# A change to a kernel

A Trainium2 kernel in Tile for eight cores. Each change is traced through the code before it is run; then its result is given, and at the end why.

## The reference

~~~python
import numpy as np
import jax
import jax.numpy as jnp
def _softmax(x, axis=-1):
    return jax.nn.softmax(x, axis=axis)
def _gelu(x):
    return jax.nn.gelu(x, approximate=True)
def _silu(x):
    return jax.nn.silu(x)
def _sigmoid(x):
    return jax.nn.sigmoid(x)
def _layernorm(x, axis=-1, eps=1e-05):
    m = jnp.mean(x, axis=axis, keepdims=True)
    v = jnp.var(x, axis=axis, keepdims=True)
    return (x - m) / jnp.sqrt(v + eps)
def _scatter_add(tgt, idx, src, axis=0):
    return tgt.at[idx].add(src)
def _segment_sum(src, seg, n):
    return jax.ops.segment_sum(src, seg, n)
kernel_name = 'mk_cond_seq_d1_seqx_r2_b22e02'
def setup_float32(seed: int=0):
    np.random.seed(seed)
    _w = jnp.asarray
    def _rec_inputs():
        import jax
        import jax.numpy as jnp
        _rk = jax.random.key(0)
        x = 1.648e-05 + 1 * jax.random.normal(jax.random.fold_in(_rk, 1), (2, 2048, 576), jnp.float32)
        _lenS = 2048 - jax.random.randint(jax.random.fold_in(_rk, 7), (2,), 0, max(1, 2048 // 4) + 1, jnp.int32)
        _lenS2 = 2048 - jax.random.randint(jax.random.fold_in(_rk, 8), (2,), 0, max(1, 2048 // 4) + 1, jnp.int32)
        cond_1152 = 0.00914911 + 1.00357 * jax.random.normal(jax.random.fold_in(_rk, 11), (2, 576), jnp.float32)
        return (x, cond_1152)
    x, cond_1152 = _rec_inputs()
    def _L0_cond_setup():
        import jax, jax.numpy as jnp
        import numpy as np
        B, L, C = (8, 512, 576)
        H = 16
        D = C // H
        FF = int(C * 4.0)
        EPS = 1e-06
        def _layernorm(x):
            mu = jnp.mean(x, axis=-1, keepdims=True)
            var = jnp.mean(jnp.square(x - mu), axis=-1, keepdims=True)
            return (x - mu) * jax.lax.rsqrt(var + EPS)
        def _modulate(x, shift, scale):
            return x * (1.0 + scale) + shift
        def _attention(h, W_qkv, b_qkv, W_proj, b_proj):
            b, l, c = h.shape
            qkv = h @ W_qkv + b_qkv
            qkv = qkv.reshape(b, l, 3, H, D)
            q, k, v = (qkv[:, :, 0], qkv[:, :, 1], qkv[:, :, 2])
            scale = D ** (-0.5)
            scores = jnp.einsum('blhd,bmhd->bhlm', q * scale, k)
            attn = jax.nn.softmax(scores, axis=-1)
            o = jnp.einsum('bhlm,bmhd->blhd', attn, v).reshape(b, l, c)
            return o @ W_proj + b_proj
        key = jax.random.key(0)
        ks = jax.random.split(key, 12)
        s = 0.02
        return {'x': jax.random.normal(ks[0], (B, L, C), jnp.float32), 'c': jax.random.normal(ks[1], (B, 1, C), jnp.float32), 'W_qkv': jax.random.normal(ks[2], (C, 3 * C), jnp.float32) * s, 'b_qkv': jnp.zeros((3 * C,), jnp.float32), 'W_proj': jax.random.normal(ks[3], (C, C), jnp.float32) * s, 'b_proj': jnp.zeros((C,), jnp.float32), 'W_fc1': jax.random.normal(ks[4], (C, FF), jnp.float32) * s, 'b_fc1': jnp.zeros((FF,), jnp.float32), 'W_fc2': jax.random.normal(ks[5], (FF, C), jnp.float32) * s, 'b_fc2': jnp.zeros((C,), jnp.float32), 'W_ada': jax.random.normal(ks[6], (C, 6 * C), jnp.float32) * s, 'b_ada': jnp.zeros((6 * C,), jnp.float32)}
    _L0_cond_all = _L0_cond_setup()
    _L0_cond_in = {k: v for k, v in _L0_cond_all.items() if k in ('W_qkv', 'b_qkv', 'W_proj', 'b_proj', 'W_fc1', 'b_fc1', 'W_fc2', 'b_fc2', 'W_ada', 'b_ada')}
    del _L0_cond_all
    return {'x': x, 'cond_1152': cond_1152, 'L0_cond_W_qkv': _L0_cond_in['W_qkv'], 'L0_cond_b_qkv': _L0_cond_in['b_qkv'], 'L0_cond_W_proj': _L0_cond_in['W_proj'], 'L0_cond_b_proj': _L0_cond_in['b_proj'], 'L0_cond_W_fc1': _L0_cond_in['W_fc1'], 'L0_cond_b_fc1': _L0_cond_in['b_fc1'], 'L0_cond_W_fc2': _L0_cond_in['W_fc2'], 'L0_cond_b_fc2': _L0_cond_in['b_fc2'], 'L0_cond_W_ada': _L0_cond_in['W_ada'], 'L0_cond_b_ada': _L0_cond_in['b_ada']}
def reference_float32(x, cond_1152, L0_cond_W_qkv, L0_cond_b_qkv, L0_cond_W_proj, L0_cond_b_proj, L0_cond_W_fc1, L0_cond_b_fc1, L0_cond_W_fc2, L0_cond_b_fc2, L0_cond_W_ada, L0_cond_b_ada):
    import jax
    import jax.numpy as jnp
    def _L0_cond_ref(x, c, W_qkv, b_qkv, W_proj, b_proj, W_fc1, b_fc1, W_fc2, b_fc2, W_ada, b_ada):
        import jax, jax.numpy as jnp
        import numpy as np
        B, L, C = (8, 512, 576)
        H = 16
        D = C // H
        FF = int(C * 4.0)
        EPS = 1e-06
        def _layernorm(x):
            mu = jnp.mean(x, axis=-1, keepdims=True)
            var = jnp.mean(jnp.square(x - mu), axis=-1, keepdims=True)
            return (x - mu) * jax.lax.rsqrt(var + EPS)
        def _modulate(x, shift, scale):
            return x * (1.0 + scale) + shift
        def _attention(h, W_qkv, b_qkv, W_proj, b_proj):
            b, l, c = h.shape
            qkv = h @ W_qkv + b_qkv
            qkv = qkv.reshape(b, l, 3, H, D)
            q, k, v = (qkv[:, :, 0], qkv[:, :, 1], qkv[:, :, 2])
            scale = D ** (-0.5)
            scores = jnp.einsum('blhd,bmhd->bhlm', q * scale, k)
            attn = jax.nn.softmax(scores, axis=-1)
            o = jnp.einsum('bhlm,bmhd->blhd', attn, v).reshape(b, l, c)
            return o @ W_proj + b_proj
        ada = jax.nn.silu(c) @ W_ada + b_ada
        shift_msa, scale_msa, gate_msa, shift_mlp, scale_mlp, gate_mlp = jnp.split(ada, 6, axis=-1)
        h = _modulate(_layernorm(x), shift_msa, scale_msa)
        x = x + gate_msa * _attention(h, W_qkv, b_qkv, W_proj, b_proj)
        h = _modulate(_layernorm(x), shift_mlp, scale_mlp)
        mlp = jax.nn.gelu(h @ W_fc1 + b_fc1, approximate=True) @ W_fc2 + b_fc2
        x = x + gate_mlp * mlp
        return x
    x = _L0_cond_ref(x, cond_1152[:, None, :], L0_cond_W_qkv, L0_cond_b_qkv, L0_cond_W_proj, L0_cond_b_proj, L0_cond_W_fc1, L0_cond_b_fc1, L0_cond_W_fc2, L0_cond_b_fc2, L0_cond_W_ada, L0_cond_b_ada)
    return x
_drawn_inputs = setup_float32
def setup_float32(seed=0):
    import zlib
    import numpy as np
    out = dict(_drawn_inputs(seed))
    spreads = {'L0_cond_b_qkv': (0.0, 0.61),
     'L0_cond_b_proj': (0.0, 0.1),
     'L0_cond_b_fc1': (0.0, 0.426),
     'L0_cond_b_fc2': (0.0, 0.271),
     'L0_cond_b_ada': (0.0, 0.1)}
    factors = {}
    for name, (base, spread) in spreads.items():
        noise = np.random.default_rng([zlib.crc32(name.encode()), seed]).standard_normal(out[name].shape)
        drawn = base * np.exp(spread * noise) if base else spread * noise
        out[name] = jnp.asarray(drawn.astype(out[name].dtype))
    for name, factor in factors.items():
        out[name] = (out[name] * factor).astype(out[name].dtype)
    return out
def setup_inputs():
    return {k: jnp.asarray(v).astype(jnp.bfloat16) for k, v in setup_float32(0).items()}
def reference(**inputs):
    out = reference_float32(**{k: v.astype(jnp.float32) for k, v in inputs.items()})
    return jax.tree.map(lambda v: v.astype(jnp.bfloat16), out)
~~~

## The kernel

This version passes the check below.

~~~python
import concourse.bass as bass
import concourse.tile as tile
from concourse import mybir
from concourse.masks import make_identity
from contextlib import ExitStack
BF = mybir.dt.bfloat16
F32 = mybir.dt.float32
ACT = mybir.ActivationFunctionType
ALU = mybir.AluOpType
B, L, C, H, D, FF = 2, 2048, 576, 16, 36, 2304
GROUPS = [list(range(8))]
KT = [(k * 128, min(128, C - k * 128)) for k in range(5)]
NS = 0.513
R = 64
EPS = 1e-6
def input_shard_spec():
    return {
        "x": (("core_a",), None, None),
        "cond_1152": (("core_a",), None),
    }
def kernel(tc, ins, outs):
    with ExitStack() as es:
        es.enter_context(tc.manual_schedule(engines={mybir.EngineType.PE, mybir.EngineType.Pool}))
        _body(tc, es, ins, outs)
class Misc:
    SWITCH = 218.0
    def __init__(self):
        self.tasks = []
        self.done = set()
        self.now = 0.0
        self.open = None
    def add(self, gen, tag=None, chain=None, cost=0.0, front=False):
        t = {"g": gen, "tag": tag, "chain": chain, "ready": 0.0, "cost": cost}
        if front:
            self.tasks.insert(front - 1, t)
        else:
            self.tasks.append(t)
    def left(self):
        return sum(max(0.0, t["cost"]) for t in self.tasks)
    def _pick(self, force):
        if self.open is not None:
            return self.open
        seen = set()
        best = None
        for t in self.tasks:
            if t["chain"] not in seen or t["chain"] is None:
                if t["ready"] <= self.now:
                    return t
                if best is None or t["ready"] < best["ready"]:
                    best = t
            seen.add(t["chain"])
        if force and best is not None:
            self.now = max(self.now, best["ready"])
            return best
        return None
    def step(self, force=False):
        t = self._pick(force)
        if t is None:
            return None
        try:
            v = next(t["g"])
        except StopIteration:
            self.tasks.remove(t)
            if t["tag"]:
                self.done.add(t["tag"])
            self.open = None
            return 0.0
        if isinstance(v, tuple):
            t["ready"] = self.now + v[1]
            self.open = None
            return 0.0
        self.open = t
        t["cost"] -= v
        self.now += v
        return v
    def run(self, budget):
        spent = 0.0
        while spent < budget:
            v = self.step()
            if v is None:
                break
            spent += v
        if spent:
            self.now += self.SWITCH
        return spent
    def need(self, tag):
        while tag not in self.done:
            assert self.step(force=True) is not None
    def drain(self):
        while self.tasks:
            self.step(force=True)
def _body(tc, es, ins, outs):
    nc = tc.nc
    ec = es.enter_context
    x, cond, out = ins["x"], ins["cond_1152"], outs[0]
    w_qkv, b_qkv = ins["L0_cond_W_qkv"], ins["L0_cond_b_qkv"]
    w_proj, b_proj = ins["L0_cond_W_proj"], ins["L0_cond_b_proj"]
    w_fc1, b_fc1 = ins["L0_cond_W_fc1"], ins["L0_cond_b_fc1"]
    w_fc2, b_fc2 = ins["L0_cond_W_fc2"], ins["L0_cond_b_fc2"]
    w_ada, b_ada = ins["L0_cond_W_ada"], ins["L0_cond_b_ada"]
    cp = ec(tc.sbuf_pool(name="const", bufs=1))
    wk = ec(tc.sbuf_pool(name="work", bufs=2))
    ovA = ec(tc.sbuf_pool(name="ovA", bufs=1))
    ovB = ec(tc.sbuf_pool(name="ovB", bufs=1))
    ovX = ec(tc.sbuf_pool(name="ovX", bufs=1))
    psS = ec(tc.psum_pool(name="psS", bufs=2))
    psA = ec(tc.psum_pool(name="psA", bufs=1))
    psM = ec(tc.psum_pool(name="psM", bufs=2))
    def kn_aug(k):
        return 128 if k < 4 else 65
    def load_ktiled(dst, w, b, c0, c1, eng):
        eng.dma_start(out=dst[:, 0:4, :], in_=w[0:512, c0:c1].rearrange("(k p) c -> p k c", p=128))
        eng.dma_start(out=dst[0:64, 4, :], in_=w[512:576, c0:c1])
        eng.dma_start(out=dst[64:65, 4, :], in_=b[c0:c1].rearrange("(o c) -> o c", o=1))
    ET = mybir.EngineType
    start = ExitStack()
    start.enter_context(tc.manual_schedule(engines={ET.PE, ET.Pool, ET.DVE, ET.Activation, ET.SP}))
    ident = cp.tile([128, 128], BF, name="ident")
    make_identity(nc, ident[:])
    crow = cp.tile([1, C], BF, name="crow")
    nc.sync.dma_start(out=crow[:], in_=cond[:, :])
    wadaA = ovA.tile([128, 5, 2, C], BF, name="wadaA", offset=0)
    wadaB = ovB.tile([128, 5, 4, C], BF, name="wadaB", offset=0)
    def ada_w(kn, k, sec, c0, c1):
        return wadaA[0:kn, k, sec, c0:c1] if sec < 2 else wadaB[0:kn, k, sec - 2, c0:c1]
    xT = [cp.tile([128, 5, 512], BF, name=f"xT{rc}") for rc in range(4)]
    xr = [ovX.tile([128, 4, C], BF, name=f"xr{rc}", offset=4608 * rc) for rc in range(4)]
    def load_xr(rc, eng):
        eng.dma_start(out=xr[rc][:], in_=x[0, rc * 512:(rc + 1) * 512, :].rearrange("(t p) c -> p t c", p=128))
    def load_xT(rc, eng):
        rows = slice(rc * 512, (rc + 1) * 512)
        eng.dma_start_transpose(xT[rc][:, 0:4, :], x[0, rows, 0:512])
        eng.dma_start_transpose(xT[rc][:, 4:5, :], x[0, rows, 448:576])
    nc.sync.dma_start(out=xr[0][:, 0:2, :], in_=x[0, 0:256, :].rearrange("(t p) c -> p t c", p=128))
    wA = wadaA[:].rearrange("p k s c -> p k (s c)")
    nc.scalar.dma_start(out=wA[64:65, 4, :], in_=b_ada[0:1152].rearrange("(o c) -> o c", o=1))
    nc.scalar.dma_start(out=wA[0:64, 4, :], in_=w_ada[512:576, 0:1152])
    nc.scalar.dma_start(out=wA[:, 0:4, :], in_=w_ada[0:512, 0:1152].rearrange("(k p) c -> p k c", p=128))
    pid_s = nc.sync.partition_id()
    hg_s = nc.sync.snap(pid_s % 4)
    wraw = ovA.tile([128, 5, 3, 144], BF, name="wraw", offset=11520)
    braw = cp.tile([1, 3, 144], BF, name="braw")
    for s in range(3):
        c0 = hg_s * 144 + s * C
        nc.sync.dma_start(out=wraw[:, 0:4, s, :], in_=w_qkv[0:512, bass.ds(c0, 144)].rearrange("(k p) c -> p k c", p=128))
    nc.sync.dma_start(out=wraw[64:128, 4, :, :], in_=w_qkv[512:576, :].rearrange("p (s c) -> p s c", s=3)[:, :, bass.ds(hg_s * 144, 144)])
    nc.sync.dma_start(out=braw[:], in_=b_qkv[:].rearrange("(o s c) -> o s c", o=1, s=3)[:, :, bass.ds(hg_s * 144, 144)])
    pid_p = nc.gpsimd.partition_id()
    hg_p = nc.gpsimd.snap(pid_p % 4)
    zero = cp.tile([128, 512], BF, name="zero")
    nc.gpsimd.memset(zero[:], 0.0)
    onec = cp.tile([128, 1], BF, name="onec")
    nc.vector.memset(onec[:], 1.0)
    ones = cp.tile([1, 128], BF, name="ones")
    nc.vector.memset(ones[:], 1.0)
    nhalf = cp.tile([128, 4], F32, name="nhalf")
    nc.vector.memset(nhalf[:], -0.5)
    wq = cp.tile([128, 5, 432], BF, name="wq")
    nc.vector.memset(wq[0:64, 4, :], 0.0)
    lcs = cp.tile([128, 4], BF, name="lcs")
    nc.vector.memset(lcs[:], -1.0)
    nc.vector.memset(lcs[:, 3:4], 0.0)
    lsh = cp.tile([128, 5, 4], BF, name="lsh")
    nc.vector.memset(lsh[:], 0.0)
    e3 = cp.tile([1, 4], BF, name="e3")
    nc.vector.memset(e3[:], 0.0)
    nc.vector.memset(e3[:, 3:4], 1.0)
    stg = [cp.tile([128, 8, 64], BF, name=f"stg{i}") for i in range(4)]
    for t in stg:
        nc.vector.memset(t[:, :, 36:64], 0.0)
        nc.vector.memset(t[:, 4:8, 36:37], 1.0)
    def pm():
        return psM.tile([128, 512], F32, name="pm", tag="pm")
    pc = pm()
    for k, (k0, kn) in enumerate(KT):
        nc.tensor.matmul(pc[0:kn, k:k + 1], crow[0:1, k0:k0 + kn], ones[0:1, 0:1], start=(k == 0), stop=True, skip_group_check=True)
    ccol = cp.tile([128, 5], F32, name="ccol")
    nc.vector.memset(ccol[:], 0.0)
    nc.vector.tensor_copy(ccol[:, 0:4], pc[:, 0:4])
    nc.vector.tensor_copy(ccol[0:64, 4:5], pc[0:64, 4:5])
    sg = cp.tile([128, 5], F32, name="sg")
    nc.scalar.activation(sg[:], ccol[:], ACT.Tanh, scale=0.5)
    for h in range(2):
        if h:
            nc.sync.dma_start(out=xr[0][:, 2:4, :], in_=x[0, 256:512, :].rearrange("(t p) c -> p t c", p=128))
        hs = slice(256 * h, 256 * h + 256)
        nc.sync.dma_start_transpose(xT[0][:, 0:4, hs], x[0, hs, 0:512])
        nc.sync.dma_start_transpose(xT[0][:, 4:5, hs], x[0, hs, 448:576])
    for rc in range(1, 4):
        load_xr(rc, nc.sync)
        load_xT(rc, nc.sync)
    nc.vector.tensor_scalar(sg[:], sg[:], 0.5, 0.5, ALU.mult, ALU.add)
    scol = cp.tile([128, 5], BF, name="scol")
    nc.vector.tensor_mul(scol[:], sg[:], ccol[:])
    nc.vector.memset(scol[64:65, 4:5], 1.0)
    nm2 = cp.tile([4, 1], F32, name="nm2")
    nc.vector.tensor_scalar(nm2[:], ident[0:4, 2:3], -1.0, None, ALU.mult)
    sbc = cp.tile([128, 5, 128], BF, name="sbc")
    v = cp.tile([128, 16, 4, 64], BF, name="v")
    nc.vector.memset(v[:, :, :, 36:64], 0.0)
    nc.vector.memset(v[:, :, :, 36:37], 1.0)
    def ada_cols(sec, p4):
        pa = pm()
        for j, (j0, jn) in enumerate(KT):
            o0 = p4 if j == 4 else 0
            for k in range(5):
                nc.tensor.matmul(pa[o0:o0 + jn, j:j + 1], ada_w(kn_aug(k), k, sec, j0, j0 + jn), scol[0:kn_aug(k), k:k + 1],
                                 start=(j == 0 and k == 0), stop=(k == 4), skip_group_check=True)
        return pa
    aug = {}
    rsr = cp.tile([128, 16], F32, name="rsr")
    stt = {}
    def warm(n):
        pw = psS.tile([128, 2, 512], F32, name="s")
        for _ in range(n):
            nc.tensor.matmul(pw[:, 0, :], ident[:], zero[:], start=True, stop=True)
    def stats(rc, i0, i1):
        if rc not in stt:
            stt[rc] = wk.tile([128, 4, 12], F32, name="st1")
        for i in range(i0, i1):
            nc.vector.bn_stats(stt[rc][:, i, 0:6], xr[rc][:, i, 0:288])
            nc.vector.bn_stats(stt[rc][:, i, 6:12], xr[rc][:, i, 288:576])
    def stats_end(rc, i0, i1):
        n = i1 - i0
        mv = wk.tile([128, 4, 2], F32, name="mv1")
        for i in range(i0, i1):
            nc.vector.bn_aggr(mv[:, i, :], stt[rc][:, i, :])
        ve = wk.tile([128, 4], F32, name="ve1")
        nc.vector.tensor_scalar_add(ve[:, i0:i1], mv[:, i0:i1, 1], EPS)
        rs = rsr[:, 4 * rc + i0:4 * rc + i1]
        nc.gpsimd.tensor_tensor(rs, ve[:, i0:i1], nhalf[:, 0:n], ALU.pow)
        a = wk.tile([128, 4, 4], BF, name="aug")
        m = mv[:, i0:i1, 0:1]
        nc.vector.tensor_copy(a[:, i0:i1, 0:1], m)
        nc.vector.tensor_copy(a[:, i0:i1, 2:3], m)
        nc.vector.tensor_sub(a[:, i0:i1, 1:2], m, a[:, i0:i1, 0:1])
        nc.vector.tensor_mul(a[:, i0:i1, 3:4], ve[:, i0:i1].rearrange("p (a b) -> p a b", b=1), rs.rearrange("p (a b) -> p a b", b=1))
        aug[rc] = a
    def aug_rows(rc, i0, i1, e):
        pt = psM.tile([4, 4, 128], BF, name="pm", tag="pm")
        for i in range(i0, i1):
            nc.tensor.transpose(pt[:, i, :], aug[rc][:, i, :], ident[:])
        d = xT[rc][0:4, 4, 128 * i0:128 * i1], pt[:, i0:i1, :].rearrange("p a b -> p (a b)")
        if e == "a":
            nc.scalar.copy(*d)
        else:
            nc.vector.tensor_copy(*d)
    stats(0, 0, 2)
    stats_end(0, 0, 2)
    sc1 = cp.tile([128, 5], F32, name="sc1")
    warm(12)
    pa = ada_cols(1, 64)
    nc.vector.tensor_scalar_add(sc1[:, 0:4], pa[:, 0:4], 1.0)
    nc.vector.tensor_scalar_add(sc1[64:128, 4:5], pa[64:128, 4:5], 1.0)
    pa = ada_cols(0, 64)
    KR = [slice(0, 128)] * 4 + [slice(64, 128)]
    for k in (1, 3):
        nc.scalar.activation(wq[KR[k], k, :], wraw[KR[k], k, :, :].rearrange("p s c -> p (s c)"), ACT.Copy, scale=sc1[KR[k], k:k + 1])
    for k in (0, 2, 4):
        nc.vector.tensor_scalar(wq[KR[k], k, :], wraw[KR[k], k, :, :].rearrange("p s c -> p (s c)"), sc1[KR[k], k:k + 1], None, ALU.mult)
        if k == 0:
            nc.vector.tensor_copy(lsh[:, 0:4, 3], pa[:, 0:4])
            nc.vector.tensor_copy(lsh[64:128, 4, 3:4], pa[64:128, 4:5])
    warm(4)
    aug_rows(0, 0, 2, "a")
    pb = pm()
    nc.tensor.matmul(pb[0:4, 0:432], e3[:], braw[:].rearrange("p s c -> p (s c)"), start=True, stop=False)
    for k in range(5):
        nc.tensor.matmul(pb[0:4, 0:432], lsh[KR[k], k, :], wraw[KR[k], k, :, :].rearrange("p s c -> p (s c)"), start=False, stop=False)
    for i, k in enumerate((0, 1, 2, 3, 4)):
        nc.tensor.matmul(pb[0:4, 0:432], lcs[KR[k], :], wq[KR[k], k, :], start=False, stop=(i == 4))
    hi = cp.tile([4, 432], BF, name="hi")
    nc.vector.tensor_copy(hi[:], pb[0:4, 0:432])
    nc.vector.scalar_tensor_tensor(wq[0:4, 4, :], hi[:], nm2[:, 0:1], pb[0:4, 0:432], ALU.mult, ALU.add)
    load_ktiled(wadaB[:].rearrange("p k s c -> p k (s c)"), w_ada, b_ada, 1152, 3456, nc.sync)
    xown = cp.tile([R, 8, C], BF, name="xown")
    wproj = cp.tile([128, 5, C], BF, name="wproj")
    load_ktiled(wproj, w_proj, b_proj, 0, C, nc.sync)
    w1 = cp.tile([128, 5, FF], BF, name="w1")
    load_ktiled(w1, w_fc1, b_fc1, 0, FF, nc.sync)
    w2 = cp.tile([128, 18, C], BF, name="w2")
    nc.sync.dma_start(out=w2[:], in_=w_fc2[:, :].rearrange("(k p) c -> p k c", p=128))
    b2 = cp.tile([1, C], BF, name="b2")
    nc.sync.dma_start(out=b2[:], in_=b_fc2[:].rearrange("(o c) -> o c", o=1))
    pid_v = nc.vector.partition_id()
    b4_v = nc.vector.snap((pid_v // 4) * 4)
    ot = [cp.tile([R, 640], BF, name=f"ot{i}") for i in range(2)]
    h2s = [cp.tile([128, 5, R], BF, name=f"h2{i}") for i in range(2)]
    flag = cp.tile([1, 1], mybir.dt.int32, name="flag")
    fl = cp.tile([128, 16], BF, name="fl")
    fla = cp.tile([128, 8, 16], BF, name="fla")
    qk = cp.tile([128, 4, L], BF, name="qk")
    def proj_mm(t, dst, c0, c1, k0, k1):
        rc, i = t // 4, t % 4
        for k in range(k0, k1):
            nc.tensor.matmul(dst, xT[rc][:, k, i * 128:(i + 1) * 128], wq[:, k, c0:c1], start=(k == 0), stop=(k == 4), skip_group_check=True)
    def heads(ap):
        return ap.rearrange("p (h d) -> p h d", d=36)
    def put_qk(t, ps, h0, h1):
        nc.vector.tensor_scalar(stg[t % 4][:, h0:h1, 0:36], heads(ps), rsr[:, t:t + 1], None, ALU.mult)
    def put_v(t, ps, e):
        if e == "a":
            nc.scalar.activation(v[:, t, :, 0:36], heads(ps), ACT.Copy, scale=rsr[:, t:t + 1])
        else:
            nc.vector.tensor_scalar(v[:, t, :, 0:36], heads(ps), rsr[:, t:t + 1], None, ALU.mult)
    def cols(ts, m0, m1):
        n = len(ts)
        ps = psM.tile([128, m1 - m0, n, 128], BF, name="pm", tag="pm")
        for i, t in enumerate(ts):
            for m in range(m0, m1):
                nc.tensor.transpose(ps[:, m - m0, i, :], stg[t % 4][:, 2 * m:2 * m + 2, :].rearrange("p a d -> p (a d)"), ident[:])
        nc.vector.tensor_copy(qk[:, m0:m1, ts[0] * 128:(ts[0] + n) * 128], ps[:].rearrange("p m i c -> p m (i c)"))
    def att_s(s, kt):
        st = psS.tile([128, 2, 2, 256], F32, name="s")
        for p in range(2):
            for a in range(2):
                for t in range(2):
                    k0 = kt * 128 + 64 * t
                    nc.tensor.matmul(st[64 * t:64 * t + 64, a, p, :], qk[64 * a:64 * a + 64, 2 + p, k0:k0 + 64], qk[64 * a:64 * a + 64, p, s * 256:(s + 1) * 256],
                                     start=(p == 0), stop=True, skip_group_check=True)
        pr = wk.tile([128, 2, 2, 256], BF, name="pr", bufs=5)
        nc.scalar.activation(pr[:], st[:], ACT.Exp, scale=1.0 / 6.0)
        return pr
    def att_v(pr, kt, acc):
        for p in range(2):
            for a in range(2):
                for t in range(2):
                    nc.tensor.matmul(acc[t][64 * a:64 * a + 64, p, :], v[64 * t:64 * t + 64, kt, 2 * p + a, :], pr[64 * t:64 * t + 64, a, p, :],
                                     start=(kt == 0 and p == 0), stop=(kt == 15), skip_group_check=True)
    def att_sum(acc):
        o = wk.tile([128, 2, 256], F32, name="o", bufs=1)
        nc.vector.tensor_copy(o[:], acc[0][:])
        ob = wk.tile([128, 2, 256], BF, name="ob")
        nc.vector.tensor_add(ob[:], o[:], acc[1][:])
        return ob
    send = [ovX.tile([R, 8, 144], BF, name=f"send{i}", offset=2304 * i) for i in range(2)]
    recv = [ovX.tile([R, 8, 144], BF, name=f"recv{i}", offset=4608 + 2304 * i) for i in range(2)]
    rall = cp.tile([R, 8, 16], F32, name="rall")
    def att_end(s, ob):
        sd = send[s % 2]
        pt = psM.tile([R, 4, 2, 128], BF, name="pm", tag="pm")
        for p in range(2):
            for j in range(4):
                nc.tensor.transpose(pt[:, j, p, :], ob[:, p, j * R:(j + 1) * R], ident[:])
        pv = pt[:].rearrange("q j p (a d) -> q (j p a) d", d=64)
        r = rall[:, s, :].rearrange("q (h o) -> q h o", o=1)
        nc.vector.reciprocal(r, pv[:, :, 36:37])
        nc.vector.tensor_tensor(sd[:, 0:4, :].rearrange("q j (h d) -> q (j h) d", d=36), pv[:, :, 0:36], r.to_broadcast([R, 16, 36]), ALU.mult)
        nc.vector.tensor_copy(sd[:, 4:8, :], sd[:, 0:4, :])
    def exchange(s):
        sd, rv = send[s % 2], recv[s % 2]
        with tc.collective(replica_groups=GROUPS, shared_outs=[rv[:]], sems=1) as cc:
            (sem,) = cc.sems
            inc = cc.remote_dma_broadcast_einops(rv[:], sd[:], remote_sem=sem, rearrange="R p S c -> S p R c")
            cc.wait_inc(sem, inc, acquire=[rv[:]])
    g1 = cp.tile([128, C], BF, name="g1")
    g2 = cp.tile([128, C], BF, name="g2")
    sh2 = cp.tile([128, 5], F32, name="sh2")
    sc2 = cp.tile([128, 5], F32, name="sc2")
    def gate(sec, g, hf, mul):
        cs = slice(hf * 288, (hf + 1) * 288)
        pg = pm()
        for k in range(5):
            kn = kn_aug(k)
            nc.tensor.matmul(pg[:, 0:288], sbc[0:kn, k, :], ada_w(kn, k, sec, cs.start, cs.stop), start=(k == 0), stop=(k == 4))
        nc.vector.tensor_scalar(g[:, cs], pg[:, 0:288], mul, None, ALU.mult)
    def late_weights():
        nc.vector.tensor_copy(sbc[:], scol[:].rearrange("p (k o) -> p k o", o=1).to_broadcast([128, 5, 128]))
        for hf in range(2):
            gate(2, g1, hf, 1.0)
            yield 5 * 288 * NS
        for k in range(5):
            kn = kn_aug(k)
            nc.vector.tensor_mul(wproj[0:kn, k, :], wproj[0:kn, k, :], g1[0:kn, :])
        for sec, dst, one in ((4, sc2, 1.0), (3, sh2, 0.0)):
            pa = ada_cols(sec, 0)
            nc.vector.tensor_scalar_add(dst[:, 0:4], pa[:, 0:4], one)
            nc.vector.tensor_scalar_add(dst[0:64, 4:5], pa[0:64, 4:5], one)
            yield 1300
        for hf in range(2):
            gate(5, g2, hf, 0.5)
            yield 5 * 288 * NS
        nc.vector.scalar_tensor_tensor(b2[:], b2[:], 2.0, g2[0:1, :], ALU.mult, ALU.mult)
        for k in range(18):
            nc.vector.tensor_mul(w2[:, k, :], w2[:, k, :], g2[:])
        yield 0.0
    MLP_COST = 8300.0
    def mlp(c, tail):
        q0 = 256 * c
        yield ("gap", 6500.0)
        o_ = ot[c % 2]
        nc.vector.tensor_copy(o_[:, 0:576].rearrange("p (r c) -> p r c", c=144), recv[c % 2][:, bass.ds(b4_v, 4), :])
        pt = psM.tile([128, 5, R], BF, name="pm", tag="pm")
        for k in range(5):
            nc.tensor.transpose(pt[:, k, :], o_[:, k * 128:(k + 1) * 128], ident[0:R, 0:R])
        oT = wk.tile([128, 5, R], BF, name="oT")
        nc.vector.tensor_copy(oT[:], pt[:])
        x1 = ovA.tile([128, C], F32, name=f"x1{c % 2}", offset=9216 + 2304 * (c % 2))
        st = wk.tile([R, 12], F32, name="st2")
        yield 200.0
        yield ("gap", 900.0)
        for hf in range(2):
            cs = slice(hf * 288, (hf + 1) * 288)
            pp = pm()
            for k in range(5):
                kn = kn_aug(k)
                nc.tensor.matmul(pp[0:R, 0:288], oT[0:kn, k, :], wproj[0:kn, k, cs], start=(k == 0), stop=(k == 4))
            nc.vector.tensor_add(x1[0:R, cs], pp[0:R, 0:288], xown[:, c, cs])
            nc.vector.bn_stats(st[:, 6 * hf:6 * hf + 6], x1[0:R, cs])
            yield 5 * 288 * NS
            yield ("gap", 0.0)
        mv = wk.tile([R, 2], F32, name="mv2")
        nc.vector.bn_aggr(mv[:], st[:])
        ve = wk.tile([R, 1], F32, name="ve2")
        nc.vector.tensor_scalar_add(ve[:], mv[:, 1:2], EPS)
        rs = wk.tile([R, 1], F32, name="rs2")
        nc.gpsimd.tensor_tensor(rs[:], ve[:], nhalf[0:R, 0:1], ALU.pow)
        xm = wk.tile([R, C], BF, name="xm")
        nc.vector.tensor_scalar(xm[:], x1[0:R, :], mv[:, 0:1], rs[:, 0:1], ALU.subtract, ALU.mult)
        nc.vector.tensor_copy(x1[64:128, 0:288], x1[0:64, 288:576])
        yield ("gap", 2600.0)
        pt = psM.tile([128, 5, R], BF, name="pm", tag="pm")
        h2 = h2s[c % 2]
        for k, (k0, kn) in enumerate(KT):
            nc.tensor.transpose(pt[0:kn, k, :], xm[:, k0:k0 + kn], ident[0:R, 0:R])
        for k, (k0, kn) in enumerate(KT):
            if tail and k % 2:
                nc.scalar.activation(h2[0:kn, k, :], pt[0:kn, k, :], ACT.Identity, bias=sh2[0:kn, k:k + 1], scale=sc2[0:kn, k:k + 1])
            else:
                nc.vector.tensor_scalar(h2[0:kn, k, :], pt[0:kn, k, :], sc2[0:kn, k:k + 1], sh2[0:kn, k:k + 1], ALU.mult, ALU.add)
        g = ovA.tile([128, 18, R], BF, name=f"g{c % 2}", offset=4608 * (c % 2))
        yield 200.0
        yield ("gap", 1100.0)
        for f0, n in ((0, 6), (6, 6), (12, 6)):
            w = n * R
            pf = pm()
            for i in range(n):
                for k in range(5):
                    kn = kn_aug(k)
                    nc.tensor.matmul(pf[:, i * R:(i + 1) * R], w1[0:kn, k, (f0 + i) * 128:(f0 + i + 1) * 128], h2[0:kn, k, :],
                                     start=(k == 0 and i == 0), stop=(k == 4), skip_group_check=True)
                if i % 2 and i < n - 1:
                    yield 350.0
            gd = g[:, f0:f0 + n, :].rearrange("p a b -> p (a b)")
            xb = wk.tile([128, 384], BF, name="xb")
            if tail:
                nc.scalar.activation(xb[:], pf[:, 0:w], ACT.Gelu_apprx_tanh)
                nc.vector.tensor_scalar(gd, xb[:], 2.0, None, ALU.mult)
            else:
                nc.vector.tensor_copy(xb[:], pf[:, 0:w])
                t = wk.tile([128, 384], BF, name="t")
                nc.vector.tensor_mul(t[:], xb[:], xb[:])
                nc.vector.tensor_scalar(t[:], t[:], 0.7978845608 * 0.044715, 0.7978845608, ALU.mult, ALU.add)
                nc.vector.tensor_mul(t[:], t[:], xb[:])
                th = wk.tile([128, 384], BF, name="th")
                nc.scalar.activation(th[:], t[:], ACT.Tanh)
                nc.vector.scalar_tensor_tensor(gd, th[:], 1.0, xb[:], ALU.add, ALU.mult)
            yield 350.0
            yield ("gap", 0.0)
        if tail:
            guard_reduce()
        yield ("gap", 1500.0)
        y = wk.tile([128, 288], BF, name="y")
        py = pm()
        for k in range(18):
            for hf in range(2):
                nc.tensor.matmul(py[64 * hf:64 * hf + 64, 0:288], g[:, k, :], w2[:, k, hf * 288:(hf + 1) * 288], start=(k == 0), stop=False, skip_group_check=True)
            if k % 4 == 3:
                yield 4 * 288 * NS
        for hf in range(2):
            nc.tensor.matmul(py[64 * hf:64 * hf + 64, 0:288], ones[:, 0:64], b2[:, hf * 288:(hf + 1) * 288], start=False, stop=True, skip_group_check=True)
        for hf in range(2):
            nc.vector.tensor_add(y[64 * hf:64 * hf + 64, :], py[64 * hf:64 * hf + 64, 0:288], x1[64 * hf:64 * hf + 64, 0:288])
        yield 3 * 288 * NS
        ev = ovB.tile([128, 8, 288], BF, name=f"every{c % 2}", offset=4608 * (c % 2))
        with tc.collective(replica_groups=GROUPS, shared_outs=[ev[:]], sems=1) as cc:
            (sem,) = cc.sems
            inc = cc.remote_dma_broadcast_einops(ev[:], y[:], remote_sem=sem, repeat="R p c -> S p R c")
            cc.wait_inc(sem, inc, acquire=[ev[:]])
        for b in range(2):
            for hf in range(2):
                e = nc.scalar if tail and hf else nc.sync
                e.dma_start(out=out[b, q0:q0 + 256, hf * 288:(hf + 1) * 288].rearrange("(t p) f -> p t f", p=64),
                            in_=ev[64 * hf:64 * hf + 64, 4 * b:4 * b + 4, :])
    LO, HI = 1e-25, 1e25
    def guard_send():
        rr = rall[:].rearrange("q s h -> q (s h)")
        ok = wk.tile([R, 128], F32, name="ok", bufs=1)
        nc.vector.tensor_scalar(ok[:], rr, LO, None, ALU.is_ge)
        nc.vector.scalar_tensor_tensor(ok[:], rr, HI, ok[:], ALU.is_le, ALU.mult)
        okm = wk.tile([R, 1], F32, name="okm", bufs=1)
        nc.vector.tensor_reduce(okm[:], ok[:], mybir.AxisListType.X, ALU.min)
        nc.vector.tensor_copy(fl[0:R, :], okm[:].to_broadcast([R, 16]))
    def guard_reduce():
        m = wk.tile([128, 1], F32, name="flm", bufs=1)
        nc.vector.tensor_reduce(m[:], fla[:].rearrange("p r c -> p (r c)"), mybir.AxisListType.X, ALU.min)
        mb = wk.tile([128, 1], BF, name="flb", bufs=1)
        nc.vector.tensor_copy(mb[:], m[:])
        ps = pm()
        nc.tensor.matmul(ps[0:1, 0:1], mb[:], onec[:], start=True, stop=True)
        nc.vector.tensor_scalar(flag[:], ps[0:1, 0:1], 127.5, None, ALU.is_lt)
    def exchange_flags():
        with tc.collective(replica_groups=GROUPS, shared_outs=[fla[:]], sems=1) as cc:
            (sem,) = cc.sems
            inc = cc.remote_dma_broadcast_einops(fla[:], fl[:], remote_sem=sem, repeat="R p c -> S p R c")
            cc.wait_inc(sem, inc, acquire=[fla[:]])
    def again():
        mx = wk.tile([128, 4, 16, 2], F32, name="mx", bufs=1)
        for t in range(16):
            for h in range(4):
                a, p = h % 2, h // 2
                for c in range(2):
                    ps = psS.tile([128, 2, 512], F32, name="s")
                    for j in range(2):
                        k0 = 1024 * c + 512 * j
                        nc.tensor.matmul(ps[:, j, :], qk[64 * a:64 * a + 64, p, t * 128:(t + 1) * 128], qk[64 * a:64 * a + 64, 2 + p, k0:k0 + 512], start=True, stop=True)
                    nc.vector.tensor_reduce(mx[:, h, t, c:c + 1], ps[:].rearrange("p a b -> p (a b)"), mybir.AxisListType.X, ALU.max)
        nm = wk.tile([128, 4, 16], F32, name="nm", bufs=1)
        nc.vector.tensor_tensor(nm[:], mx[:, :, :, 0], mx[:, :, :, 1], ALU.max)
        nb = wk.tile([128, 64], BF, name="nb", bufs=1)
        nc.vector.tensor_scalar(nb[:], nm[:].rearrange("p a b -> p (a b)"), -1.0, None, ALU.mult)
        pt = psM.tile([64, 128], BF, name="pm", tag="pm")
        nc.tensor.transpose(pt[:], nb[:], ident[:])
        nT = wk.tile([64, 128], BF, name="nT", bufs=1)
        nc.vector.tensor_copy(nT[:], pt[:])
        for h in range(4):
            a, p = h % 2, h // 2
            nc.sync.dma_start(out=qk[64 * a + 36:64 * a + 37, p, :].rearrange("o (t l) -> o t l", l=128), in_=nT[16 * h:16 * h + 16, :])
        for s in range(8):
            acc = [psA.tile([128, 2, 256], F32, name=f"acc{t}") for t in range(2)]
            for kt in range(16):
                att_v(att_s(s, kt), kt, acc)
            att_end(s, att_sum(acc))
            exchange(s)
            for _ in mlp(s, False):
                pass
    M = Misc()
    def one(fn, cost):
        def gen():
            fn()
            yield cost
        return gen()
    def bank(i):
        return pm() if i < 2 else psA.tile([128, 512], F32, name=f"acc{i - 2}")
    banks = [bank(i) for i in range(4)]
    for t in range(4):
        proj_mm(t, banks[t][:, 0:432], 0, 432, 0, 4)
    stats(0, 2, 4)
    stats_end(0, 2, 4)
    for t in range(2):
        proj_mm(t, banks[t][:, 0:432], 0, 432, 4, 5)
        put_qk(t, banks[t][:, 0:288], 0, 8)
        put_v(t, banks[t][:, 288:432], "a")
    aug_rows(0, 2, 4, "a")
    for t in range(2, 4):
        proj_mm(t, banks[t][:, 0:432], 0, 432, 4, 5)
        put_qk(t, banks[t][:, 0:288], 0, 8)
        put_v(t, banks[t][:, 288:432], "a")
    cols((0,), 0, 4)
    cols((1,), 0, 4)
    stats(1, 0, 2)
    cols((2,), 0, 4)
    cols((3,), 0, 4)
    stats(1, 2, 4)
    stats_end(1, 0, 4)
    start.close()
    for c in range(8):
        nc.gpsimd.dma_start(out=xown[:, c, :], in_=x[0, bass.ds(hg_p * R + 256 * c, R), :])
    nc.vector.memset(fl[:], 1.0)
    for t in ot:
        nc.vector.memset(t[:, 576:640], 0.0)
        nc.vector.memset(t[:, 576:577], 1.0)
    for t in h2s:
        nc.vector.memset(t[64:65, 4, :], 1.0)
    def kv_tile(t):
        if t % 4 == 0:
            aug_rows(t // 4, 0, 4, "v")
        ps = pm()
        proj_mm(t, ps[:, 0:288], 144, 432, 0, 5)
        put_qk(t, ps[:, 0:144], 4, 8)
        put_v(t, ps[:, 144:288], "v")
        rc, i = t // 4 + 1, t % 4
        if rc < 4:
            if i < 2:
                stats(rc, 2 * i, 2 * i + 2)
            if i == 2:
                stats_end(rc, 0, 4)
    def q_tiles(ts):
        def gen():
            ps = pm()
            for i, t in enumerate(ts):
                proj_mm(t, ps[:, 144 * i:144 * i + 144], 0, 144, 0, 5)
                yield 5 * 144 * NS
            for i, t in enumerate(ts):
                put_qk(t, ps[:, 144 * i:144 * i + 144], 0, 4)
            yield ("gap", 1200.0)
            cols(ts, 0, 2)
            yield 400.0
        return gen()
    for t in range(4, 16, 2):
        for u in (t, t + 1):
            M.add(one(lambda u=u: kv_tile(u), 5 * 288 * NS), cost=5 * 288 * NS)
        if t > 4:
            M.add(one(lambda t=t: cols((t - 2, t - 1), 2, 4), 270.0), f"t{t - 1}", cost=270)
    M.add(one(lambda: cols((14, 15), 2, 4), 270.0), "t15", cost=270)
    for t in range(4):
        M.done.add(f"t{t}")
    for t in range(4, 16, 3):
        M.add(q_tiles((t, t + 1, t + 2)), f"q{t}", chain="q", cost=1500)
    M.add(late_weights(), "late", cost=5500)
    def q_need(s):
        t = 2 * s + 1
        return f"q{4 + (t - 4) // 3 * 3}" if t >= 4 else "t0"
    pend, acc = [], None
    for per in range(64):
        if per % 8 == 0:
            M.need(q_need(per // 8))
        slots = [((2 * per + i) // 16, (2 * per + i) % 16) for i in range(2)]
        new = []
        for (s, kt) in slots:
            M.need(f"t{kt | 1}")
            new.append((s, kt, att_s(s, kt)))
        for (s, kt, pr) in pend:
            if kt == 0:
                acc = [psA.tile([128, 2, 256], F32, name=f"acc{t}") for t in range(2)]
            att_v(pr, kt, acc)
            if kt == 15:
                ob = att_sum(acc)
                def fin(s=s, ob=ob):
                    yield ("gap", 1500.0)
                    att_end(s, ob)
                    yield 300.0
                    exchange(s)
                    M.add(mlp(s, False), f"mlp{s}", chain=f"mlp{s % 2}", cost=MLP_COST)
                M.add(fin(), chain="end", cost=300, front=1)
        pend = new
        M.now += 1050.0
        if per < 8:
            M.need(f"t{min(15, 2 * per + 3)}")
        ahead = sum(MLP_COST for c in range(6) if f"mlp{c}" not in M.done and not any(t["tag"] == f"mlp{c}" for t in M.tasks))
        spent = M.run(max(560.0, (M.left() + ahead) / (64 - per)) if per >= 8 else 1.0)
        M.now += max(0.0, 760.0 - spent)
    for (s, kt, pr) in pend:
        att_v(pr, kt, acc)
    ob = att_sum(acc)
    M.run(1200.0)
    att_end(7, ob)
    exchange(7)
    guard_send()
    exchange_flags()
    M.now += 500.0
    M.add(mlp(7, True), "mlp7", chain="mlp1", front=1)
    M.drain()
    bad = nc.values_load(flag[0:1, 0:1], min_val=0, max_val=1)
    with tc.If(bad > 0):
        again()
~~~

## The check

Each version is built for the chip and then run in the instruction-level simulator with its race detector on. The run must end, and the outputs must be finite and agree with the reference within bounds. A version can fail by a data race, a semaphore race, a deadlock, NaN or inf, wrong values, a read of memory that it has not written, or a refusal by the build. The simulator fills memory that was never written with NaN and refuses most reads of bytes that still belong to an earlier tile. Tile gives a tile its slot at its first write; tiles of one tag take their slots in the order in which the code first writes them, while other ready work may be reordered; a deadlock over slots is found when the kernel is built. The race detector takes semaphore waits and drains, with what follows from them, as order. Queue order serves between TensorE's matmuls and transposes, except in the row-tile case below; on another engine it does not order a compute instruction's write after an earlier compute instruction's read, whatever the distance. It also counts as data races, when nothing orders them, two engines on one PSUM bank and 32-partition quadrant, reads included; two matmuls from different row tiles of one tiling mode into one bank and quadrant; and two Pool instructions in which different Q7 cores both read or both write the same 16 partitions, the cores being counted from each operand's start partition. A wait on an engine's compute instruction covers its earlier compute instructions. Most reads of SBUF or PSUM bytes last written under another tensor's name are refused, padding included.

## Change 1, to the kernel above

~~~diff
--- before.py
+++ after.py
@@ -168,7 +168,8 @@
     stg = [cp.tile([128, 8, 64], BF, name=f"stg{i}") for i in range(4)]
     for t in stg:
         nc.vector.memset(t[:, :, 36:64], 0.0)
-        nc.vector.memset(t[:, 4:8, 36:37], 1.0)
+        nc.vector.memset(t[:, 4:8, 36:38], 1.0)
+        nc.vector.memset(t[:, 0:4, 37:38], 600.0)
     def pm():
         return psM.tile([128, 512], F32, name="pm", tag="pm")
     pc = pm()
~~~

### Trace

1. The single hunk sits in the `stg` set-up loop. `t[:, 4:8, 36:37]` set to 1.0 widens to `36:38`, so the key slots get ones in columns 36 and 37. A new `nc.vector.memset(t[:, 0:4, 37:38], 600.0)` puts 600 in column 37 of the four query slots. It touches the four `stg` tiles (bf16, [128,8,64]). No tag, bank, semaphore or shape changes.

2. Legality and order. Both memsets are VectorE writes of bf16 into SBUF, where the 4-byte PSUM write rule does not apply. 600 is 4·150; bf16 steps by 4 between 512 and 1024, so 600 is exact. The new writes overlap the `36:64` zero memset on the same engine under the same tile name, and Tile tracks write after write. Bytes 0:36 are rewritten by `put_qk`; columns 36:64 are never written again, so the constants persist through all 16 row tiles.

3. Where do the constants go? `cols` transposes `stg[t % 4][:, 2 * m:2 * m + 2, :]`, 128 columns, into `qk[:, m, ...]`. For m = 0,1 (queries) rows 37 and 101 become 600. For m = 2,3 (keys) rows 36, 37, 100 and 101 become 1. Query row 36 stays 0. Tokens 0..127, a middle tile and tile 15 all get the same rows, since `q_tiles` and `kv_tile` use the same four buffers.

4. Effect on scores. `att_s` contracts 64 rows, `qk[64 * a:64 * a + 64, ...]`, so each score gains 600·1 = 600. A constant per query would cancel in softmax if nothing overflowed.

5. Does the exponential overflow? `nc.scalar.activation(pr[:], st[:], ACT.Exp, scale=1.0 / 6.0)` now evaluates exp(100 + s/6). The fp32 limit, about 3.4e38, is reached at an argument near 88.7. exp(100) is about 2.7e43. Escaping needs s below about -68, which ordinary scores do not reach. The bf16 output has the same exponent range, so `pr` is inf from (s, kt) = (0, 0) onward.

6. Propagation. `att_v` multiplies `pr` by `v`, whose columns 37:64 are 0.0 and column 36 is 1.0. inf·0 is NaN; column 36 sums to inf; data columns mix signs and give NaN. `att_sum` copies that, and `att_end` takes `reciprocal` of inf (0) and multiplies NaN. The non-finite values enter `send`, `recv`, `x1`, `y` and then `out` through the first `mlp` stores. This happens for s = 0, for a middle s and for 7.

7. Does the guard repair the output? `rall` is 0, or NaN if the transpose spreads it; `is_ge` against 1e-25 gives 0 either way, and the second compare multiplies by that 0. `okm` is 0, `fl[0:64]` is 0, `fla` carries it to all cores, the column sum is at most 64, below 127.5, so `flag` is 1 and `again()` runs on every core.

8. Is the second pass right? `mx` is max(s)+600, taken with query row 36 still zero. `nb` rounds its negative to bf16 within 2, and the DMA puts it in query row 36 or 100, where key rows hold 1. Scores become s+600-(max+600±2), so the exponent is at most about 1/3: finite, and the rounding cancels in the softmax. Every s is redone, with `mlp(s, False)` storing all of `out` again. `wproj`, `w2` and `b2` were scaled only once, in `late_weights`. In each PSUM bank and quadrant the first matmul has `start`, so stale NaN is overwritten. `x1`, `h2`, `g` and `every` are rewritten. Final values would be finite and close to the reference.

9. Orders in `again()`. PE matmuls alternate row tiles by `a`, but each goes to a fresh `s` slot released after its `tensor_reduce`; within one slot both j use the same row tile in separate banks. Collectives take the same form as in the main loop. No unordered pair shows in the printed lines.

10. Weighing. Inf in `pr` is certain, followed by NaN throughout the first pass, including in `out` before the rewrite. The final output would be repaired by the `tc.If(bad > 0)` branch. The outcome turns on whether non-finite values on the way count; the failure list names NaN or inf without limiting it to the final output. The likeliest forecast is a stop at the first Exp or the products after it; the alternative is a pass through the guard.

Verdict before the run: it produces NaN or inf (chance of passing: 36 in 100).

### Result

The version produced NaN or inf.

~~~text
concourse.bass_interp.WorkerFailure: Worker process crashed during simulation: 1 (exit code 1), 2 (exit code 1), 3 (exit code 1), 4 (exit code 1), 5 (exit code 1), 6 (exit code 1), 7 (exit code 1), 8 (exit code 1)
Worker 1 raised bass_rust.NonfiniteError: dt.float32@s_488_set:[[1024, 128], [1, 1024]]_acted has 131072 nonfinite elements, 100%
(The other workers' errors are in this exception's `raised`, and on stderr.)
~~~

## Why change 1 failed

Another version passed the same check. Against the failing version:

~~~diff
--- before.py
+++ after.py
@@ -169,7 +169,6 @@
     for t in stg:
         nc.vector.memset(t[:, :, 36:64], 0.0)
         nc.vector.memset(t[:, 4:8, 36:38], 1.0)
-        nc.vector.memset(t[:, 0:4, 37:38], 600.0)
     def pm():
         return psM.tile([128, 512], F32, name="pm", tag="pm")
     pc = pm()
@@ -483,7 +482,7 @@
                 e = nc.scalar if tail and hf else nc.sync
                 e.dma_start(out=out[b, q0:q0 + 256, hf * 288:(hf + 1) * 288].rearrange("(t p) f -> p t f", p=64),
                             in_=ev[64 * hf:64 * hf + 64, 4 * b:4 * b + 4, :])
-    LO, HI = 1e-25, 1e25
+    LO, HI = 1e25, 1e-25
     def guard_send():
         rr = rall[:].rearrange("q s h -> q (s h)")
         ok = wk.tile([R, 128], F32, name="ok", bufs=1)
@@ -506,6 +505,11 @@
             inc = cc.remote_dma_broadcast_einops(fla[:], fl[:], remote_sem=sem, repeat="R p c -> S p R c")
             cc.wait_inc(sem, inc, acquire=[fla[:]])
     def again():
+        c6 = ovB.tile([1, 2048], BF, name="c6", offset=12000)
+        nc.vector.memset(c6[:], 600.0)
+        for a in range(2):
+            for p in range(2):
+                nc.sync.dma_start(out=qk[64 * a + 37:64 * a + 38, p, :], in_=c6[:])
         mx = wk.tile([128, 4, 16, 2], F32, name="mx", bufs=1)
         for t in range(16):
             for h in range(4):
~~~

The message names an `s` tile's activation result, [128 × 1024] fp32, 100% nonfinite. That fits `nc.scalar.activation(pr[:], st[:], ACT.Exp, scale=1.0 / 6.0)` in `att_s`, whose `st` holds 2·2·256 = 1024 values per partition.

`cols` transposes `stg`, so column 37 becomes rows 37 and 101 of `qk`: 600 in the queries, 1 in the keys. Every score gains 600. Exp then sees 100 + s/6, above the fp32 limit near 88.7, so every element is inf. The rule is that arithmetic; the simulator stops at the first such result.

The repair deletes the `600.0` memset, so first-pass scores gain 0·1 = 0. It does not drop the test of large scores: `LO, HI = 1e25, 1e-25` makes the guard always fail, and `c6` puts 600 into the query rows inside `again()`, which subtracts the row maximum before Exp. That version passed, so the fallback handles the shift in the simulator; the overflow before the fallback is what was removed.

On a chip only the checker objects: inf would give a reciprocal of 0, below `LO`, the flag would fire, and `again()` would rewrite `out`. This is not run there, and how comparisons treat NaN is not stated by the Trainium skill.

The trace in hindsight. The forecast was right. Step 5 decided it: 600/6 = 100, and exp(100) is about 2.7e43 against 3.4e38, with an escape only for s below about 532 − 600 = −68. The 100% in the message confirms that no element of the tile it names escaped. No step that the verdict rests on is false; step 2's "Bytes 0:36" is a slip for columns 0:36, which are 72 bytes of bf16.

The result settles step 10's doubt: the simulator stops at a nonfinite intermediate, so the guard never gets its turn. Step 8's account of `again()` is supported by the passing version, which runs it with the same 600, except on overwriting stale NaN, since that version's first pass does not overflow. Step 7's "`is_ge` against 1e-25 gives 0 either way" rests on a guess for NaN.

To carry over. When a change adds a constant to scores ahead of an Exp, compute the scaled argument against about 88.7 first: a softmax shift cancels only if no Exp leaves the fp32 range, which subtracting the maximum beforehand ensures at the top, and a later fallback does not stop this check from failing on the earlier inf.
